# A change to a kernel

A Trainium2 kernel in Tile for eight cores. Each change is traced through the code before it is run; then its result is given, and at the end why.

## The inputs

From the reference program:

~~~python
kernel_name = 'mk_prb_d1_jaxref_r8_7e4c6c'
~~~

The reference program's inputs, by name, type and shape, before any split over the cores:

~~~text
L0_attn_hidden_states: bfloat16 [4, 1024, 128]
L0_attn_Wq: bfloat16 [1024, 128]
L0_attn_Wk: bfloat16 [1024, 128]
L0_attn_Wv: bfloat16 [1024, 128]
L0_attn_Wa: bfloat16 [16, 128]
L0_attn_ba: bfloat16 [16]
L0_attn_Wb: bfloat16 [16, 128]
L0_attn_bb: bfloat16 [16]
L0_attn_conv_q_w: bfloat16 [1024, 1, 4]
L0_attn_conv_q_b: bfloat16 [1024]
L0_attn_conv_k_w: bfloat16 [1024, 1, 4]
L0_attn_conv_k_b: bfloat16 [1024]
L0_attn_conv_v_w: bfloat16 [1024, 1, 4]
L0_attn_conv_v_b: bfloat16 [1024]
L0_attn_Wg: bfloat16 [1024, 128]
L0_attn_bg: bfloat16 [1024]
L0_attn_Wo: bfloat16 [128, 1024]
L0_ffn_gate_w: bfloat16 [128, 8]
L0_ffn_gate_b: bfloat16 [8]
L0_ffn_w1: bfloat16 [8, 128, 512]
L0_ffn_b1: bfloat16 [8, 512]
L0_ffn_w2: bfloat16 [8, 512, 128]
L0_ffn_b2: bfloat16 [8, 128]
~~~

## The kernel

This version passes the check below.

~~~python
from concourse import mybir
import concourse.bass as bass
from concourse.kernels.custom_comms.mesh import tile_mesh_allgather_device
F32 = mybir.dt.float32
BF = mybir.dt.bfloat16
ALU = mybir.AluOpType
ACTF = mybir.ActivationFunctionType
AX = mybir.AxisListType
GROUP = [list(range(8))]
NEG = -30000.0
def input_shard_spec():
    b = ("core_a", "core_b")
    spec = {"L0_attn_hidden_states": (b, None, None), "L0_attn_Wo": (None, "hbm")}
    for n in ("Wq", "Wk", "Wv", "Wa", "Wb", "Wg"):
        spec["L0_attn_" + n] = ("hbm", None)
    for n in ("conv_q_w", "conv_k_w", "conv_v_w"):
        spec["L0_attn_" + n] = ("hbm", None, None)
    for n in ("conv_q_b", "conv_k_b", "conv_v_b", "bg", "ba", "bb"):
        spec["L0_attn_" + n] = ("hbm",)
    spec["L0_ffn_w1"] = ("hbm", None, None)
    spec["L0_ffn_w2"] = ("hbm", None, None)
    spec["L0_ffn_b1"] = ("hbm", None)
    spec["L0_ffn_b2"] = ("hbm", None)
    return spec
def bc(ap, shape):
    return ap.to_broadcast(shape)
def kernel(tc, ins, outs):
    nc = tc.nc
    A = {k[8:]: v for k, v in ins.items() if k.startswith("L0_attn_")}
    M = {k[7:]: v for k, v in ins.items() if k.startswith("L0_ffn_")}
    out = outs[0]
    NT = 8
    pid = nc.vector.partition_id()
    import contextlib
    st = contextlib.ExitStack()
    with st:
        P = lambda name, bufs=1: st.enter_context(tc.sbuf_pool(name=name, bufs=bufs))
        cst = P("cst")
        per = P("per")
        wk = P("wk", 2)
        w1p = P("w1p", 1)
        dr = st.enter_context(tc.tile_pool(name="dr", bufs=1, space=bass.MemoryType.DRAM))
        ps = st.enter_context(tc.psum_pool(name="ps", bufs=1))
        NB = {"n": 3, "s": 3, "g": 2}
        def psum(shape, dt=F32, tag="g"):
            return ps.tile(shape, dt, name="ps_" + tag, tag=tag, bufs=NB[tag])
        V, S, G, T = nc.vector, nc.scalar, nc.gpsimd, nc.tensor
        x = per.tile([128, NT, 128], BF, name="x")
        nc.sync.dma_start(out=x[:], in_=A["hidden_states"][0].rearrange("(n p) d -> p n d", p=128))
        wrawt = per.tile([128, 4, 4, 128], BF, name="wrawt", tag="wraw")
        wraw = {}
        cw = {}
        for n in ("k", "v", "q"):
            cw[n] = per.tile([128, 4, 4], BF, name="cw" + n)
            (nc.scalar if n == "k" else nc.gpsimd).dma_start(out=cw[n][:], in_=A[f"conv_{n}_w"].rearrange("(t p) o k -> p t (o k)", p=128))
        for n in ("k", "v", "q", "g"):
            wraw[n] = wrawt[:, "kvqg".index(n)]
            eng = nc.sync if n in "vg" else nc.scalar
            eng.dma_start(out=wraw[n], in_=A["W" + n].rearrange("(t p) d -> p t d", p=128))
        ones = cst.tile([128, 512], BF, name="ones")
        V.memset(ones[:], 1.0)
        ident = cst.tile([128, 128], BF, name="ident")
        G.affine_select(ident[:], ones[:, 0:128], pattern=[[-1, 128]], compare_op=ALU.is_equal, fill=0.0, base=0, channel_multiplier=1)
        wab = per.tile([16, 128], BF, name="wab")
        nc.sync.dma_start(out=wab[0:8, :], in_=A["Wa"][:, :])
        nc.sync.dma_start(out=wab[8:16, :], in_=A["Wb"][:, :])
        bab = per.tile([1, 16], BF, name="bab")
        nc.sync.dma_start(out=bab[:, 0:8], in_=A["ba"][None, :])
        nc.sync.dma_start(out=bab[:, 8:16], in_=A["bb"][None, :])
        brow = per.tile([128, 2, 512], BF, name="brow")
        G.memset(brow[:], 0.0)
        nc.scalar.dma_start(out=brow[0:1, 0, :], in_=A["conv_k_b"][None, :])
        nc.scalar.dma_start(out=brow[0:1, 1, :], in_=A["conv_v_b"][None, :])
        gw = per.tile([128, 8], BF, name="gw")
        nc.sync.dma_start(out=gw[:], in_=M["gate_w"][:, :])
        gb = per.tile([1, 8], BF, name="gb")
        nc.sync.dma_start(out=gb[:], in_=M["gate_b"][None, :])
        wo = per.tile([128, 4, 128], BF, name="wo")
        nc.sync.dma_start(out=wo[:], in_=A["Wo"].rearrange("d (t c) -> d t c", c=128))
        bcol_b = per.tile([128, 2, 4], BF, name="bcol_b")
        nc.gpsimd.dma_start(out=bcol_b[:, 0, :], in_=A["conv_q_b"].rearrange("(t p) -> p t", p=128))
        nc.gpsimd.dma_start(out=bcol_b[:, 1, :], in_=A["bg"].rearrange("(t p) -> p t", p=128))
        mb1b = per.tile([128, 4, 4], BF, name="mb1b")
        nc.gpsimd.dma_start(out=mb1b[:], in_=M["b1"].rearrange("e (f p) -> p e f", p=128))
        mb2 = per.tile([4, 128], BF, name="mb2")
        nc.sync.dma_start(out=mb2[:], in_=M["b2"][:, :])
        mw = per.tile([128, 2, 2048], BF, name="mw", tag="mw")
        mw1 = mw[:, 0].rearrange("p (e f) -> p e f", e=4)
        mw2 = mw[:, 1].rearrange("p (e f d) -> p e f d", e=4, f=4)
        nc.sync.dma_start(out=mw1, in_=M["w1"].rearrange("e d f -> d e f"))
        nc.sync.dma_start(out=mw2, in_=M["w2"].rearrange("e (f p) d -> p e f d", p=128))
        blk = cst.tile([128, 128], BF, name="blk")
        G.memset(blk[:], 0.0)
        G.memset(blk[0:64, 0:64], 1.0)
        G.memset(blk[64:128, 64:128], 1.0)
        tri = cst.tile([128, 128], BF, name="tri")
        G.affine_select(tri[:], blk[:], pattern=[[1, 128]], compare_op=ALU.is_ge, fill=0.0, base=0, channel_multiplier=-1)
        strl = cst.tile([128, 128], BF, name="strl")
        G.affine_select(strl[:], blk[:], pattern=[[-1, 128]], compare_op=ALU.is_gt, fill=0.0, base=0, channel_multiplier=1)
        negm = cst.tile([128, 512], BF, name="negm")
        for i in range(4):
            G.tensor_scalar(negm[:, i * 128:(i + 1) * 128], tri[:], -NEG, NEG, ALU.mult, ALU.add)
        act = {"cls": None, "prev": [], "cur": []}
        def tab(cls, bi):
            if act["cls"] != cls:
                act["prev"], act["cur"], act["cls"] = act["cur"], [], cls
            for p in act["prev"]:
                tc.add_manual_dep(bi.ins, p.ins.name, mybir.DependencyInfo(mybir.DependencyClass.NoSync, mybir.DependencyReason.DATA), reason="act table phase")
            act["cur"].append(bi)
            return bi
        def rsqrt(dst, src, shape, nm):
            y = wk.tile(shape, F32, name="rs_y" + nm, bufs=1)
            t = wk.tile(shape, F32, name="rs_t" + nm, bufs=1)
            V.tensor_scalar(y[:].bitcast(mybir.dt.int32), src.bitcast(mybir.dt.int32), -0.5, 1597463007.0, ALU.mult, ALU.add)
            for it in range(3):
                V.tensor_tensor(t[:], y[:], y[:], ALU.mult)
                V.tensor_tensor(t[:], t[:], src, ALU.mult)
                V.tensor_scalar(t[:], t[:], -0.5, 1.5, ALU.mult, ALU.add)
                V.tensor_tensor(dst if it == 2 else y[:], y[:], t[:], ALU.mult)
        stats = wk.tile([128, NT, 6], F32, name="stats")
        mv = per.tile([128, NT, 2], F32, name="mv")
        for n in range(NT):
            V.bn_stats(stats[:, n, :], x[:, n, :])
            V.bn_aggr(mv[:, n, :], stats[:, n, :])
        rstd = per.tile([128, NT], F32, name="rstd")
        vpe = wk.tile([128, NT], F32, name="vpe")
        V.tensor_scalar(vpe[:], mv[:, :, 1], 1e-5, None, ALU.add)
        rsqrt(rstd[:], vpe[:], [128, NT], "l")
        xn = per.tile([128, NT, 128], BF, name="xn", tag="xn")
        xnT = per.tile([128, 3 + 1024], BF, name="xnT")
        V.memset(xnT[:, 0:3], 0.0)
        xT = per.tile([128, 1024], BF, name="xT", tag="xn")
        for hf in range(2):
            pt = psum([128, 4, 128], BF, "s")
            for n4 in range(4):
                n = hf * 4 + n4
                V.tensor_scalar(xn[:, n, :], x[:, n, :], mv[:, n, 0:1], rstd[:, n:n + 1], ALU.subtract, ALU.mult)
                T.transpose(pt[:, n4, :], xn[:, n, :], ident[:])
            V.tensor_copy(xnT[:, 3 + hf * 512:3 + hf * 512 + 512], pt[:].rearrange("p a b -> p (a b)"))
        wabT = per.tile([128, 16], BF, name="wabT")
        pt = psum([128, 16], BF, "g")
        T.transpose(pt[:], wab[:], ident[0:16, 0:16])
        V.tensor_copy(wabT[:], pt[:])
        pz = psum([128, NT, 16], F32, "g")
        for n in range(NT):
            T.matmul(pz[:, n, :], lhsT=xnT[:, 3 + n * 128:3 + (n + 1) * 128], rhs=wabT[:], start=(n == 0), stop=False, skip_group_check=True)
            T.matmul(pz[:, n, :], lhsT=ones[0:1, 0:128], rhs=bab[:], start=False, stop=True, skip_group_check=True)
        sp = per.tile([128, NT, 16], F32, name="sp")
        z = wk.tile([128, NT, 16], F32, name="z")
        V.tensor_scalar(z[:], pz[:], -1.0, None, ALU.mult)
        az = wk.tile([128, NT, 16], F32, name="az")
        S.activation(az[:], z[:], ACTF.Abs)
        tab("e0", S.activation(az[:], az[:], ACTF.Exp, scale=-1.0))
        tab("l0", S.activation(az[:], az[:], ACTF.Ln, bias=1.0))
        V.tensor_scalar(z[:], z[:], 0.0, None, ALU.max)
        V.tensor_tensor(sp[:], z[:], az[:], ALU.add)
        la = per.tile([128, NT, 8], BF, name="la")
        V.tensor_scalar(la[:], sp[:, :, 0:8], -1.0, None, ALU.mult)
        WTt = per.tile([128, 3, 4, 4, 128], BF, name="WTt", tag="wtt")
        WT = {}
        k_ = 0
        for n in ("k", "v", "q"):
            WT[n] = WTt[:, "kvq".index(n)]
            for ct in range(4):
                dg = wk.tile([128, 4, 128], BF, name="dg", tag="GB", bufs=4)
                (V if n != "q" else G).tensor_tensor(dg[:], bc(ident[:, None, :], [128, 4, 128]), bc(cw[n][:, ct, :, None], [128, 4, 128]), ALU.mult)
                pw = psum([128, 4, 128], F32, "n")
                T.matmul(pw[:], lhsT=wraw[n][:, ct, :], rhs=dg[:], start=True, stop=True)
                if n == "v" and ct % 2:
                    V.tensor_copy(WT[n][:, :, ct, :], pw[:])
                else:
                    S.copy(WT[n][:, :, ct, :], pw[:])
                k_ += 1
        bcol = per.tile([128, 2, 4], F32, name="bcol")
        G.tensor_copy(bcol[:], bcol_b[:])
        mb1 = per.tile([128, 4, 4], F32, name="mb1")
        G.tensor_copy(mb1[:], mb1b[:])
        pg = psum([128, 2, 64], F32, "g")
        T.matmul(pg[:, 0, :], lhsT=tri[:], rhs=la[:].rearrange("p n h -> p (n h)"), start=True, stop=True)
        T.matmul(pg[:, 1, :], lhsT=strl[:], rhs=la[:].rearrange("p n h -> p (n h)"), start=True, stop=True)
        gam = per.tile([128, 2, NT, 8], F32, name="gam")
        tab("e1", S.activation(gam[:].rearrange("p a n h -> p a (n h)"), pg[:], ACTF.Exp))
        sqb = per.tile([128, NT, 8], F32, name="sqb")
        tab("e1", S.activation(sqb[:], sp[:, :, 8:16], ACTF.Exp, scale=-0.5))
        Kr = per.tile([128, NT, 512], BF, name="Kr")
        Vr = per.tile([128, NT, 512], BF, name="Vr")
        KQT = per.tile([128, 2, 4, 1024], BF, name="KQT")
        GT = per.tile([128, 4, 1024], BF, name="GT", tag="gt")
        yg = GT
        Krv = Kr[:].rearrange("p n (h d) -> p n h d", h=8)
        Vrv = Vr[:].rearrange("p n (h d) -> p n h d", h=8)
        ss = per.tile([128, NT, 8], F32, name="ss")
        rho = per.tile([128, NT, 8], F32, name="rho")
        xy = per.tile([128, 2, NT, 8], F32, name="xy")
        NH = 4
        Hbs = [per.tile([128, 4, 128], BF, name=f"Hb{i}") for i in range(NH)]
        Tec = per.tile([128, 32, 64], BF, name="Tec")
        TTec = per.tile([128, 32, 64], BF, name="TTec")
        TTe = per.tile([128, 32, 128], BF, name="TTe", tag="tte")
        Xf = [per.tile([128, 8, 128], BF, name=f"Xf{i}") for i in range(2)]
        X2f = [per.tile([128, 8, 128], BF, name=f"X2f{i}") for i in range(2)]
        TT2f = [per.tile([128, 8, 128], BF, name=f"TT2f{i}") for i in range(3)]
        AIT = per.tile([128, 32, 128], BF, name="AIT")
        PTs = [per.tile([128, 32, 128], BF, name="PT0", tag="pt0"), None]
        Es, GBs, tl, W2 = {}, {}, {}, {}
        def proj_kv(n):
            for j, w in enumerate(("k", "v")):
                pk = psum([128, 512], F32, "n")
                for k in range(4):
                    T.matmul(pk[:], lhsT=xnT[:, n * 128 + k:n * 128 + k + 128], rhs=WT[w][:, k, :, :], start=(k == 0), stop=False)
                T.matmul(pk[:], lhsT=ones[:, 0:128], rhs=brow[:, j, :], start=False, stop=True)
                tab("s0", S.activation((Kr, Vr)[j][:, n, :], pk[:], ACTF.Silu))
                if j == 0:
                    ksq = wk.tile([128, 512], BF, name="ksq")
                    G.tensor_tensor(ksq[:], Kr[:, n], Kr[:, n], ALU.mult)
                    V.tensor_reduce(ss[:, n], ksq[:].rearrange("p (h d) -> p h d", h=8), AX.X, ALU.add)
                yield
        def proj_q(hf):
            for ct in range(4):
                pq = psum([128, 512], F32, "n")
                for k in range(4):
                    T.matmul(pq[:], lhsT=WT["q"][:, k, ct, :], rhs=xnT[:, hf * 512 + k:hf * 512 + k + 512], start=(k == 0), stop=(k == 3))
                tab("s0", S.activation(KQT[:, 1, ct, hf * 512:hf * 512 + 512], pq[:], ACTF.Silu, bias=bcol[:, 0, ct:ct + 1]))
                yield
        def proj_g():
            for ct in range(4):
                for hf in range(2):
                    pq = psum([128, 512], F32, "n")
                    T.matmul(pq[:], lhsT=WgT[:, ct, :], rhs=xnT[:, 3 + hf * 512:3 + hf * 512 + 512], start=True, stop=True)
                    tab("s0", S.activation(GT[:, ct, hf * 512:hf * 512 + 512], pq[:], ACTF.Silu, bias=bcol[:, 1, ct:ct + 1]))
                    yield
        def rhos(n):
            V.tensor_scalar(ss[:, n], ss[:, n], 1e-24, None, ALU.max)
            rsqrt(rho[:, n], ss[:, n], [128, 8], "k")
            V.tensor_tensor(rho[:, n], rho[:, n], sqb[:, n], ALU.mult)
            scale(V, Krv[:, n], Krv[:, n], rho[:, n])
            scale(V, Vrv[:, n], Vrv[:, n], sqb[:, n])
            yield
        def scale(eng, dst, src, sc):
            eng.tensor_tensor(dst, src, bc(sc[:, :, None], [128, 8, 64]), ALU.mult)
        def sumsq(which, n, sq):
            pq = psum([128, 8, 64], F32, "g")
            for h in range(8):
                T.matmul(pq[:, h, :], lhsT=Es[n][:, h, :], rhs=sq[:, h, :], start=(h == 0), stop=True, skip_group_check=True)
            V.tensor_reduce(xy[:, which, n, :], pq[:], AX.X, ALU.max)
        def prepE(n, cls):
            le = wk.tile([128, 8, 128], BF, name="le", bufs=2)
            (V if n in (1, 3) else G).tensor_tensor(le[:], bc(tri[:, None, :], [128, 8, 128]), bc(la[:, n, :, None], [128, 8, 128]), ALU.mult)
            if n < 6:
                E = wk.tile([128, 8, 128], BF, name="E", bufs=5)
            else:
                E = wtb[:, 32 + (n - 6) * 8:40 + (n - 6) * 8, :]
            Es[n] = E
            for i in range(2):
                pe = psum([128, 512], F32, "g")
                T.matmul(pe[:], lhsT=strl[:], rhs=le[:, i * 4:i * 4 + 4, :], start=True, stop=False)
                T.matmul(pe[:], lhsT=ident[:], rhs=negm[:], start=False, stop=True)
                tab(cls, S.activation(E[:, i * 4:i * 4 + 4, :].rearrange("p a b -> p (a b)"), pe[:], ACTF.Exp))
            yield
            lx = wk.tile([128, 8, 64], BF, name="lx", bufs=1)
            G.tensor_copy(lx[:], bc(la[:, n, :, None], [128, 8, 64]))
            pb = psum([128, 4, 128], F32, "g")
            for hp in range(4):
                T.matmul(pb[:, hp, :], lhsT=lx[:, 2 * hp:2 * hp + 2, :].rearrange("p r d -> p (r d)"), rhs=tri[:], start=True, stop=True)
            GBs[n] = wk.tile([128, 4, 128], BF, name="GB", tag="GB", bufs=4)
            tab(cls, S.activation(GBs[n][:], pb[:], ACTF.Exp))
            yield
        def prepK(n, tg):
            t0 = n * 128
            g0 = (n % 4) * 8
            E, PT = Es[n], PTs[n // 4]
            pt = psum([128, 4, 128], BF, tg)
            for hp in range(4):
                T.transpose(pt[:, hp, :], Kr[:, n, hp * 128:hp * 128 + 128], ident[:])
            S.copy(KQT[:, 0, :, t0:t0 + 128], pt[:])
            yield
            for j, dst in enumerate((AIT, PT)):
                for par in range(2):
                    rows = slice(par * 64, par * 64 + 64)
                    pm = psum([128, 4, 128], F32, tg)
                    for hp in range(4):
                        T.matmul(pm[:, hp, :], lhsT=KQT[rows, 0, hp, t0:t0 + 128], rhs=KQT[rows, j, hp, t0:t0 + 128], start=True, stop=True)
                    V.tensor_tensor(dst[:, g0 + par:g0 + 8:2, :], pm[:], E[:, par:8:2, :], ALU.mult)
                    yield
                if j == 0:
                    G.affine_select(AIT[:, g0:g0 + 8, :], AIT[:, g0:g0 + 8, :], pattern=[[0, 8], [-1, 128]], compare_op=ALU.not_equal, fill=1.0, base=0, channel_multiplier=1)
        def prepL(n):
            t0 = n * 128
            ksq = wk.tile([128, 8, 64], BF, name="ksq")
            V.tensor_tensor(ksq[:], Krv[:, n], Krv[:, n], ALU.mult)
            sumsq(1, n, ksq)
            yield
            KG = wk.tile([128, 8, 64], BF, name="KG", bufs=4)
            Kt = wk.tile([128, 8, 64], BF, name="Kt", bufs=4)
            tl[n] = (KG, Kt)
            scale(G, KG[:], Krv[:, n], gam[:, 0, n])
            scale(G, Kt[:], Krv[:, n], gam[:, 1, n])
            V.tensor_tensor(KQT[:, 0, :, t0:t0 + 128], KQT[:, 1, :, t0:t0 + 128], GBs[n][:], ALU.mult)
            yield
        def t16(b):
            cpt = wk.tile([128, 32, 32], BF, name="cpt", tag="cT", bufs=1)
            for q in range(4):
                r = slice(q * 32, q * 32 + 32)
                V.tensor_copy(cpt[r, :, :], AIT[r, :, q * 32:q * 32 + 32])
            yield
            Ad = wk.tile([128, 33, 32], BF, name="Ad", tag="AT", bufs=1)
            V.transpose(Ad[:, 0:32, :], cpt[:].rearrange("p g t -> p t g"))
            yield
            Td = wk.tile([128, 33, 32], BF, name="Td", bufs=1)
            Tf = Td[:].rearrange("p a b -> p (a b)")
            G.memset(Td[:], 0.0)
            G.memset(Tf[:, 0:1024:33], 1.0)
            def diag16(t):
                return t[:].rearrange("p a b -> p (a b)").rearrange("p (b x) -> p b x", b=2)[:, :, 0:512].rearrange("p b (t s) -> p b t s", s=32)
            Tv, Av = diag16(Td), diag16(Ad)
            for r in range(15):
                m, w = 15 - r, r + 1
                tmp = wk.tile([128, 2, 15, 16], BF, name="tmp", bufs=2)
                V.tensor_tensor(tmp[:, :, 0:m, 0:w], bc(Av[:, :, r + 1:16, r:r + 1], [128, 2, m, w]), bc(Tv[:, :, r:r + 1, 0:w], [128, 2, m, w]), ALU.mult)
                V.tensor_tensor(Tv[:, :, r + 1:16, 0:w], Tv[:, :, r + 1:16, 0:w], tmp[:, :, 0:m, 0:w], ALU.subtract)
                if r % 2:
                    yield
            Tc = wk.tile([128, 32, 32], BF, name="Tc", tag="cT", bufs=1)
            TTc = wk.tile([128, 32, 32], BF, name="TTc", tag="AT", bufs=1)
            V.transpose(Tc[:].rearrange("p g s -> p s g"), Td[:, 0:32, :].rearrange("p t s -> p s t"))
            yield
            V.transpose(TTc[:].rearrange("p g t -> p t g"), Td[:, 0:32, :])
            yield
            for q in range(4):
                r = slice(q * 32, q * 32 + 32)
                cc_ = (q % 2) * 32
                V.tensor_copy(Tec[r, :, cc_:cc_ + 32], Tc[r, :, :])
                (S.copy if q % 2 else G.tensor_copy)(TTe[r, :, q * 32:q * 32 + 32], TTc[r, :, :])
            for q in range(4):
                r = slice(q * 32, q * 32 + 32)
                cc_ = (q % 2) * 32
                (S.copy if q % 2 else G.tensor_copy)(TTec[r, :, cc_:cc_ + 32], TTc[r, :, :])
            yield
        def newton(n):
            KG = tl[n][0]
            g0 = (n % 4) * 8
            Xc = wk.tile([128, 8, 64], BF, name="Xc", bufs=2)
            T1 = wk.tile([128, 8, 64], BF, name="T1c", bufs=2)
            TT1 = wk.tile([128, 8, 64], BF, name="TT1c", bufs=2)
            X, X2, TT2 = Xf[n % 2], X2f[n % 2], TT2f[n % 3]
            def mm(lhs, rhs):
                pp = psum([128, 8, 64], F32, "n")
                for g in range(8):
                    T.matmul(pp[:, g, :], lhsT=lhs[:, g, :], rhs=rhs[:, g, :], start=True, stop=True)
                return pp
            i2 = bc(ident2[:, None, :], [128, 8, 64])
            a, tec, ttec, tte = AIT[:, g0:g0 + 8], Tec[:, g0:g0 + 8], TTec[:, g0:g0 + 8], TTe[:, g0:g0 + 8]
            lo, hi = slice(0, 64), slice(64, 128)
            pp = mm(a, tec)
            V.tensor_tensor(Xc[:], i2, pp[:], ALU.subtract)
            yield
            for q in (lo, hi):
                G.tensor_copy(X[q, :, q], Xc[q])
            pp = mm(tte, Xc)
            S.copy(T1[:], pp[:])
            yield
            pp = mm(a, T1)
            for q in (lo, hi):
                V.tensor_tensor(X2[q, :, q], bc(ident2[q, None, :], [64, 8, 64]), pp[q], ALU.subtract)
            pp = mm(X, ttec)
            S.copy(TT1[:], pp[:])
            yield
            pp = mm(X2, TT1)
            for q in (lo, hi):
                S.copy(TT2[q, :, q], pp[q])
            yield
            pw = psum([128, 4, 128], F32, "n")
            for par in range(2):
                for hp in range(4):
                    T.matmul(pw[par * 64:par * 64 + 64, hp, :], lhsT=KG[:, 2 * hp + par, :], rhs=TT2[:, 2 * hp + par, :], start=(hp == 0), stop=True, skip_group_check=True)
            WKT = wk.tile([128, 4, 128], BF, name="WKT", bufs=4)
            S.activation(WKT[:], pw[:], ACTF.Copy, scale=-1.0)
            W2[n] = (WKT, TT2)
            yield
        def pair(ap):
            return ap.rearrange("p (h r) d -> p h (r d)", r=2)
        def scan(n):
            WKT, TT2 = W2[n]
            Kt, GB, PT = tl[n][1], GBs[n], PTs[n // 4]
            g0 = (n % 4) * 8
            t0 = n * 128
            U = wk.tile([128, 8, 64], BF, name="U", bufs=2)
            pu = psum([128, 8, 64], F32, "s")
            for h in range(8):
                T.matmul(pu[:, h, :], lhsT=TT2[:, h, :], rhs=Vrv[:, n, h, :], start=(h == 0), stop=False, skip_group_check=True)
            po = None
            first = True
            for cp in range(2):
                c = 2 * n + cp
                H0, H1 = Hbs[c % NH], Hbs[(c + 1) % NH]
                rows = slice(cp * 64, cp * 64 + 64)
                if c < 15:
                    dgm = wk.tile([128, 4, 128], BF, name="dgm", bufs=3)
                    G.tensor_tensor(dgm[:], bc(ident[:, None, :], [128, 4, 128]), bc(GB[:, :, cp * 64 + 63:cp * 64 + 64], [128, 4, 128]), ALU.mult)
                for hp in range(4):
                    T.matmul(pair(pu[rows])[:, hp, :], lhsT=WKT[:, hp, cp * 64:cp * 64 + 64], rhs=H0[:, hp, :], start=False, stop=True, skip_group_check=True)
                V.tensor_copy(U[rows, 0:4, :], pu[rows, 0:4, :])
                S.copy(U[rows, 4:8, :], pu[rows, 4:8, :])
                yield
                if c < 15:
                    ph = psum([128, 4, 128], F32, "s")
                    for hp in range(4):
                        T.matmul(ph[:, hp, :], lhsT=dgm[:, hp, :], rhs=H0[:, hp, :], start=(hp == 0), stop=False, skip_group_check=True)
                    for hp in range(4):
                        T.matmul(ph[:, hp, :], lhsT=pair(Kt[rows])[:, hp], rhs=pair(U[rows])[:, hp], start=False, stop=True, skip_group_check=True)
                    V.tensor_copy(H1[0:64, :, 0:64], ph[0:64, :, 0:64])
                    S.copy(H1[64:128, :, 64:128], ph[64:128, :, 64:128])
                if po is None:
                    po = psum([128, 4, 128], F32, "s")
                for hp in range(4):
                    T.matmul(po[:, hp, cp * 64:cp * 64 + 64], lhsT=H0[:, hp, :], rhs=KQT[:, 0, hp, t0 + cp * 64:t0 + cp * 64 + 64], start=first, stop=False, skip_group_check=True)
                    first = False
                yield
            usq = wk.tile([128, 8, 64], BF, name="usq", bufs=1)
            S.activation(usq[:], pu[:], ACTF.Square)
            for hp in range(4):
                for par in range(2):
                    T.matmul(po[par * 64:par * 64 + 64, hp, :], lhsT=U[:, 2 * hp + par, :], rhs=PT[:, g0 + 2 * hp + par, :], start=False, stop=True, skip_group_check=True)
            V.tensor_tensor(yg[:, :, t0:t0 + 128], po[:], GT[:, :, t0:t0 + 128], ALU.mult)
            sumsq(0, n, usq)
            yield
        def sequential():
            for ct in range(4):
                for hf in range(2):
                    pq = psum([128, 512], F32, "g")
                    T.matmul(pq[:], lhsT=WgT[:, ct, :], rhs=xnT[:, 3 + hf * 512:3 + hf * 512 + 512], start=True, stop=True)
                    S.activation(GT[:, ct, hf * 512:hf * 512 + 512], pq[:], ACTF.Silu, bias=bcol[:, 1, ct:ct + 1])
            qd = dr.tile([1024, 512], BF, name="qd")
            kd = dr.tile([1024, 512], BF, name="kd")
            ad = dr.tile([1024, 8], F32, name="ad")
            aa = wk.tile([128, NT, 8], F32, name="aa", tag="sxy", bufs=1)
            S.activation(aa[:], sp[:, :, 0:8], ACTF.Exp, scale=-1.0)
            nc.sync.dma_start(out=ad[:, :].rearrange("(n p) h -> p n h", p=128), in_=aa[:])
            VT = KQT[:, 0]
            for n in range(NT):
                pt = psum([128, 4, 128], BF, "g")
                for hp in range(4):
                    T.transpose(pt[:, hp, :], KQT[:, 1, hp, n * 128:n * 128 + 128], ident[:])
                qs = wk.tile([128, 512], BF, name="qs", tag="ksq")
                V.tensor_copy(qs[:], pt[:].rearrange("p a b -> p (a b)"))
                nc.sync.dma_start(out=qd[n * 128:n * 128 + 128, :], in_=qs[:])
                nc.sync.dma_start(out=kd[n * 128:n * 128 + 128, :], in_=Kr[:, n, :])
                pt = psum([128, 4, 128], BF, "g")
                for hp in range(4):
                    T.transpose(pt[:, hp, :], Vr[:, n, hp * 128:hp * 128 + 128], ident[:])
                V.tensor_copy(VT[:, :, n * 128:n * 128 + 128], pt[:])
            f1 = wk.tile([128, 2, 4, 64], F32, name="f1", tag="T1", bufs=1)
            st_, w = f1[:, 0], f1[:, 1]
            V.memset(f1[:], 0.0)
            with tc.For_i(0, 1024, 1) as t:
                kq = wk.tile([128, 2, 4, 64], BF, name="kq", tag="ksq")
                ab = wk.tile([128, 4], F32, name="ab", tag="ab", bufs=1)
                uu = wk.tile([128, 3, 4], F32, name="uu", tag="uu", bufs=1)
                for par in range(2):
                    r = slice(par * 64, par * 64 + 64)
                    for j, d in enumerate((kd, qd)):
                        nc.sync.dma_start(out=kq[r, j], in_=bc(d[bass.ds(t, 1), :].rearrange("o (h r d) -> o r h d", r=2, d=64)[:, par], [64, 4, 64]))
                    nc.sync.dma_start(out=ab[r, :], in_=bc(ad[bass.ds(t, 1), :].rearrange("o (h r) -> o r h", r=2)[:, par], [64, 4]))
                V.tensor_tensor(w, st_, kq[:, 0], ALU.mult)
                V.tensor_reduce(uu[:, 0], w, AX.X, ALU.add)
                V.tensor_tensor(uu[:, 0], uu[:, 0], ab[:], ALU.mult)
                V.tensor_tensor(uu[:, 1], VT[:, :, bass.ds(t, 1)].rearrange("p h o -> p (h o)"), uu[:, 0], ALU.subtract)
                V.tensor_tensor(st_, st_, bc(ab[:, :, None], [128, 4, 64]), ALU.mult)
                V.tensor_tensor(w, kq[:, 0], bc(uu[:, 1, :, None], [128, 4, 64]), ALU.mult)
                V.tensor_tensor(st_, st_, w, ALU.add)
                V.tensor_scalar(st_, st_, -5.0, 5.0, ALU.max, ALU.min)
                V.tensor_tensor(w, st_, kq[:, 1], ALU.mult)
                V.tensor_reduce(uu[:, 2], w, AX.X, ALU.add)
                V.tensor_tensor(yg[:, :, bass.ds(t, 1)], uu[:, 2, :, None], GT[:, :, bass.ds(t, 1)], ALU.mult)
        def drive(*gs):
            gs = [g if isinstance(g, tuple) else (g, 1) for g in gs]
            while gs:
                keep_ = []
                for g, k in gs:
                    alive = True
                    for _ in range(k):
                        if next(g, g) is g:
                            alive = False
                            break
                    if alive:
                        keep_.append((g, k))
                gs = keep_
        def chain(*gs):
            for g in gs:
                yield from (g() if callable(g) else g)
        def call(f, *a):
            f(*a)
            yield
        drive(chain(*[prepE(n, "e1") for n in range(4)]))
        ident2 = cst.tile([128, 64], F32, name="ident2")
        for q in (0, 64):
            G.tensor_scalar(ident2[q:q + 64, :], ident[q:q + 64, q:q + 64], 2.0, None, ALU.mult)
        utri = cst.tile([128, 128], BF, name="utri")
        G.affine_select(utri[:], ones[:, 0:128], pattern=[[1, 128]], compare_op=ALU.is_ge, fill=0.0, base=0, channel_multiplier=-1)
        srow = cst.tile([128, 2, 128], F32, name="srow")
        for i in range(2):
            G.affine_select(srow[:, i, :], ones[:, 0:128], pattern=[[0, 128]], compare_op=ALU.is_equal, fill=0.0, base=-(i * 64 + 63), channel_multiplier=1)
        ctab = cst.tile([128, 8, 10], F32, name="ctab")
        G.memset(ctab[:], 0.0)
        for b in range(1, 4):
            for r in range(0, 2 * b, 2):
                G.memset(ctab[:, 2 * b:2 * b + 2, r:r + 1], 1.0)
        for p in range(8):
            G.memset(ctab[:, p:p + 1, 8 + p % 2:9 + p % 2], 1.0)
        for i in range(NH):
            G.memset(Hbs[i][:], 0.0)
        for tz in [TTe, Tec, TTec] + Xf + X2f + TT2f:
            G.memset(tz[:].bitcast(F32), 0.0)
        kv = [proj_kv(n) for n in range(8)]
        drive(chain(kv[0], rhos(0), kv[1], proj_q(0), rhos(1)))
        drive(chain(kv[2], prepK(0, "s"), rhos(2), kv[3], prepK(1, "s"), rhos(3), prepK(2, "s"), prepK(3, "s")))
        WgT = per.tile([128, 4, 128], BF, name="WgT")
        WoT = per.tile([128, 4, 128], BF, name="WoT")
        pt = psum([128, 8, 128], BF, "g")
        for ct in range(4):
            T.transpose(pt[:, ct, :], wraw["g"][:, ct, :], ident[:])
            T.transpose(pt[:, 4 + ct, :], wo[:, ct, :], ident[:])
        V.tensor_copy(WgT[:], pt[:, 0:4, :])
        V.tensor_copy(WoT[:], pt[:, 4:8, :])
        csel = cst.tile([128, 10], F32, name="csel")
        V.tensor_copy(csel[:], ctab[:, bass.ds(pid, 1), :].rearrange("p a b -> p (a b)"))
        for hf in range(2):
            pt = psum([128, 4, 128], BF, "g")
            for n4 in range(4):
                T.transpose(pt[:, n4, :], x[:, hf * 4 + n4, :], ident[:])
            V.tensor_copy(xT[:, hf * 512:hf * 512 + 512], pt[:].rearrange("p a b -> p (a b)"))
        drive((t16(0), 2), chain(*[g for n in range(4, 8) for g in (kv[n], rhos(n))], proj_q(1), proj_g()))
        drive(chain(*[prepL(n) for n in range(1)]))
        wtb = per.tile([128, 48, 128], BF, name="wtb", tag="wtt")
        PTs[1] = wtb[:, 0:32, :]
        wl = per.tile([128, NT, 4], F32, name="wl")
        wlT = per.tile([4, NT, 128], BF, name="wlT")
        acc = per.tile([128, NT, 128], F32, name="acc", tag="wraw")
        G.tensor_scalar(acc[:], x[:], 0.5, None, ALU.mult)
        def moe(hf, e):
            hT = wk.tile([128, 4, 512], BF, name="hT", bufs=1)
            for f in range(4):
                pf = psum([128, 512], F32, "g")
                T.matmul(pf[:], lhsT=mw1[:, e, f * 128:(f + 1) * 128], rhs=xnT[:, 3 + hf * 512:3 + hf * 512 + 512], start=True, stop=True)
                S.activation(hT[:, f, :], pf[:], ACTF.Relu, bias=mb1[:, e, f:f + 1])
                if f == 1:
                    yield
            yield
            po = psum([128, 4, 128], F32, "g")
            for t4 in range(4):
                for f in range(4):
                    T.matmul(po[:, t4, :], lhsT=hT[:, f, t4 * 128:(t4 + 1) * 128], rhs=mw2[:, e, f, :], start=(f == 0 and t4 == 0), stop=(f == 3), skip_group_check=True)
            for t4 in range(4):
                n = hf * 4 + t4
                V.scalar_tensor_tensor(acc[:, n, :], po[:, t4, :], wl[:, n, e:e + 1], acc[:, n, :], ALU.mult, ALU.add)
            yield
        def outproj(dst, n0, nn):
            po = psum([128, 4, 128], F32, "g")
            first = True
            for t4 in range(nn):
                n = n0 + t4
                T.matmul(po[:, t4, :], lhsT=wlT[:, n, :], rhs=mb2[:], start=first, stop=False, skip_group_check=True)
                first = False
                for hp in range(4):
                    T.matmul(po[:, t4, :], lhsT=yg[:, hp, n * 128:(n + 1) * 128], rhs=WoT[:, hp, :], start=False, stop=(hp == 3), skip_group_check=True)
            V.tensor_tensor(dst, po[:, 0:nn, :], acc[:, n0:n0 + nn, :], ALU.add)
        def exchange(part, every):
            tile_mesh_allgather_device(tc, every[:], part[:].rearrange("p n d -> p (n d)"), "R p f -> S p R f", replica_groups=GROUP)
        def finish(every, n0, nn):
            ev = every[:].rearrange("p (b h) (n d) -> p b h n d", h=2, d=128)
            for b in range(0, 4, 2):
                V.tensor_tensor(res[:, b:b + 2, n0:n0 + nn], ev[:, b:b + 2, 0], ev[:, b:b + 2, 1], ALU.add)
                for b_ in (b, b + 1):
                    (nc.sync, nc.scalar)[b_ % 2].dma_start(out=out[b_, n0 * 128:(n0 + nn) * 128].rearrange("(n p) d -> p n d", p=128), in_=res[:, b_, n0:n0 + nn])
        drive(newton(0))
        drive(chain(*[prepL(n) for n in range(1, 2)]))
        def routing():
            plg = psum([128, NT, 8], F32, "g")
            for n in range(NT):
                T.matmul(plg[:, n, :], lhsT=xT[:, n * 128:(n + 1) * 128], rhs=gw[:], start=(n == 0), stop=True, skip_group_check=True)
            pcs = psum([128, 2, 8], F32, "g")
            T.matmul(pcs[:, 0, :], lhsT=ones[:, 0:128], rhs=gw[:], start=True, stop=True, skip_group_check=True)
            T.matmul(pcs[:, 1, :], lhsT=ones[0:1, 0:128], rhs=gb[:], start=False, stop=True, skip_group_check=True)
            csb = wk.tile([128, 2, 8], F32, name="csb")
            V.tensor_copy(csb[:], pcs[:])
            lg = per.tile([128, NT, 8], F32, name="lg")
            t8 = wk.tile([128, NT, 8], F32, name="t8")
            V.tensor_tensor(t8[:], bc(mv[:, :, 0:1], [128, NT, 8]), bc(csb[:, 0:1, :], [128, NT, 8]), ALU.mult)
            V.tensor_tensor(lg[:], plg[:], t8[:], ALU.subtract)
            V.tensor_tensor(lg[:], lg[:], bc(rstd[:, :, None], [128, NT, 8]), ALU.mult)
            V.tensor_tensor(lg[:], lg[:], bc(csb[:, 1:2, :], [128, NT, 8]), ALU.add)
            mx = per.tile([128, NT, 8], F32, name="mx")
            for n in range(NT):
                V.max(mx[:, n, :], lg[:, n, :])
            sel = per.tile([128, NT, 8], BF, name="sel")
            V.tensor_tensor(sel[:], lg[:], bc(mx[:, :, 1:2], [128, NT, 8]), ALU.is_ge)
            pr = psum([128, NT + 1, 8], F32, "g")
            T.matmul(pr[:, 0:NT, :], lhsT=utri[:], rhs=sel[:], start=True, stop=False, skip_group_check=True)
            for m in range(NT):
                T.matmul(pr[:, m + 1:NT + 1, :], lhsT=ones[:, 0:128], rhs=bc(sel[:, m:m + 1, :], [128, NT - m, 8]), start=False, stop=(m == NT - 1), skip_group_check=True)
            rk = per.tile([128, NT + 1, 8], F32, name="rk")
            V.tensor_copy(rk[:], pr[:])
            cnt = per.tile([128, 8], F32, name="cnt")
            V.tensor_copy(cnt[:], rk[:, NT, :])
            call = per.tile([128, 8, 8], F32, name="call")
            tile_mesh_allgather_device(tc, call[:], cnt[:], "R p f -> S p R f", replica_groups=GROUP)
            pre = wk.tile([128, 8, 8], F32, name="pre")
            V.tensor_tensor(pre[:], call[:], bc(csel[:, 0:8, None], [128, 8, 8]), ALU.mult)
            pfx = wk.tile([128, 8], F32, name="pfx")
            V.tensor_reduce(pfx[:], pre[:].rearrange("p r e -> p e r"), AX.X, ALU.add)
            V.tensor_tensor(rk[:, 0:NT, :], rk[:, 0:NT, :], bc(pfx[:, None, :], [128, NT, 8]), ALU.add)
            keep = wk.tile([128, NT, 8], F32, name="keep")
            V.tensor_scalar(keep[:], rk[:, 0:NT, :], 640.0, None, ALU.is_le)
            V.tensor_tensor(keep[:], keep[:], sel[:], ALU.mult)
            ex = wk.tile([128, NT, 8], F32, name="ex")
            V.tensor_tensor(ex[:], lg[:], bc(mx[:, :, 0:1], [128, NT, 8]), ALU.subtract)
            tab("e2", S.activation(ex[:], ex[:], ACTF.Exp))
            den = wk.tile([128, NT], F32, name="den")
            V.tensor_tensor(den[:], mx[:, :, 1], mx[:, :, 0], ALU.subtract)
            tab("e2", S.activation(den[:], den[:], ACTF.Exp))
            V.tensor_scalar(den[:], den[:], 1.0, None, ALU.add)
            V.reciprocal(den[:], den[:])
            V.tensor_tensor(ex[:], ex[:], keep[:], ALU.mult)
            V.tensor_tensor(ex[:], ex[:], bc(den[:, :, None], [128, NT, 8]), ALU.mult)
            wl2 = wk.tile([128, NT, 4], F32, name="wl2")
            V.tensor_scalar(wl[:], ex[:, :, 0:4], csel[:, 8:9], None, ALU.mult)
            V.tensor_scalar(wl2[:], ex[:, :, 4:8], csel[:, 9:10], None, ALU.mult)
            V.tensor_tensor(wl[:], wl[:], wl2[:], ALU.add)
            wlb = per.tile([128, NT, 4], BF, name="wlb")
            V.tensor_copy(wlb[:], wl[:])
            pt = psum([4, NT, 128], BF, "g")
            for n in range(NT):
                T.transpose(pt[:, n, :], wlb[:, n, :], ident[:])
            V.tensor_copy(wlT[:], pt[:])
            yield
        drive(chain(*[(lambda n=n: scan(n)) for n in range(4)]),
              (chain(*[g for n in range(1, 4) for g in ((lambda n=n: newton(n)), (lambda n=n: prepL(n + 1) if n < 3 else iter(())), prepE(n + 3, "e2"))], prepE(7, "e2"),
                     *[prepK(n, "g") for n in range(4, 8)], t16(1)), 3),
              chain(routing(), *[moe(0, e) for e in range(4)]))
        drive(chain(*[prepL(n) for n in range(4, 8)]))
        drive((lambda: newton(4))())
        part0 = per.tile([128, 4, 128], BF, name="part0")
        part1 = per.tile([128, 3, 128], BF, name="part1")
        part2 = per.tile([128, 1, 128], BF, name="part2")
        ev0 = per.tile([128, 8, 512], BF, name="ev0", tag="pt0")
        evx = per.tile([128, 4096], BF, name="evx", tag="tte")
        ev1 = evx[:, 0:3072].rearrange("p (r f) -> p r f", r=8)
        ev2 = evx[:, 3072:4096].rearrange("p (r f) -> p r f", r=8)
        def send(part, ev, n0, nn):
            outproj(part[:], n0, nn)
            exchange(part, ev)
        def recv(ev, n0, nn):
            finish(ev, n0, nn)
        def early():
            send(part0, ev0, 0, 4)
            yield
        drive(chain(*[(lambda n=n: scan(n)) for n in range(4, 7)]),
              (chain(*[(lambda n=n: newton(n)) for n in range(5, 8)]), 1),
              chain(early(), *[moe(1, e) for e in range(4)]))
        res = per.tile([128, 4, NT, 128], BF, name="res", tag="mw")
        drive((lambda: scan(7))(), call(send, part1, ev1, 4, 3), call(recv, ev0, 0, 4))
        send(part2, ev2, 7, 1)
        recv(ev1, 4, 3)
        recv(ev2, 7, 1)
        pse = psum([128, 2, 128], F32, "g")
        pga = psum([128, 2, 64], F32, "g")
        for i in range(2):
            T.matmul(pga[:, i, :], lhsT=srow[:, i, :], rhs=gam[:, 0].rearrange("p n h -> p (n h)"), start=(i == 0), stop=True, skip_group_check=True)
            T.matmul(pse[:, i, :], lhsT=srow[:, i, :], rhs=xy[:].rearrange("p a n h -> p (a n h)"), start=(i == 0), stop=True, skip_group_check=True)
        gend = wk.tile([128, 2, 8, 17], F32, name="gend", bufs=1)
        xend = wk.tile([128, 2, 8, 17], F32, name="xend", bufs=1)
        car = wk.tile([128, 2, 8, 17], F32, name="car", bufs=1)
        V.memset(gend[:, :, :, 0:1], 0.0)
        V.memset(xend[:, :, :, 0:1], 0.0)
        for i in range(2):
            for a in range(2):
                V.tensor_copy(gend[:, a, :, 1 + i:17:2], pga[:, i, :].rearrange("p (n h) -> p h n", h=8))
                V.tensor_copy(xend[:, a, :, 1 + i:17:2], pse[:, i, a * 64:a * 64 + 64].rearrange("p (n h) -> p h n", h=8))
        V.tensor_tensor_scan(car[:].rearrange("p a h c -> p (a h c)"), gend[:].rearrange("p a h c -> p (a h c)"), xend[:].rearrange("p a h c -> p (a h c)"), 0.0, ALU.mult, ALU.add)
        sxy = wk.tile([128, 2, NT, 8], F32, name="sxy", bufs=1)
        for i in range(2):
            r = slice(i * 64, i * 64 + 64)
            for a in range(2):
                V.tensor_tensor(sxy[r, a], car[r, a, :, i:16:2].rearrange("p h n -> p n h"), gam[r, 0], ALU.mult)
        V.tensor_tensor(sxy[:], sxy[:], xy[:], ALU.add)
        okt = wk.tile([128, NT * 8], F32, name="okt", bufs=1)
        V.tensor_tensor(okt[:], sxy[:, 0].rearrange("p n h -> p (n h)"), sxy[:, 1].rearrange("p n h -> p (n h)"), ALU.mult)
        V.tensor_scalar(okt[:], okt[:], 4.95 * 4.95, None, ALU.is_le)
        okm = per.tile([128, 8], BF, name="okm", bufs=1)
        V.tensor_reduce(okm[:], okt[:].rearrange("p (n h) -> p h n", h=8), AX.X, ALU.min)
        okall = per.tile([128, 8, 8], BF, name="okall")
        tile_mesh_allgather_device(tc, okall[:], okm[:], "R p f -> S p R f", replica_groups=GROUP)
        okc = wk.tile([1, 1], F32, name="okc", bufs=1)
        pok = psum([1, 64], F32, "g")
        T.matmul(pok[:], lhsT=ones[:, 0:1], rhs=okall[:].rearrange("p a b -> p (a b)"), start=True, stop=True)
        V.tensor_reduce(okc[:], pok[:], AX.X, ALU.add)
        oki = wk.tile([1, 1], mybir.dt.int32, name="oki", bufs=1)
        V.tensor_copy(oki[:], okc[:])
        nok = nc.values_load(oki[0:1, 0:1], min_val=0, max_val=8192)
        with tc.If(nok < 8192):
            sequential()
            for a_ in ((part0, ev0, 0, 4), (part1, ev1, 4, 3), (part2, ev2, 7, 1)):
                send(*a_)
                recv(*a_[1:])
~~~

## The check

Each version is built for the chip and then run in the instruction-level simulator with its race detector on. The run must end, and the outputs must be finite and agree with the reference within bounds. A version can fail by a data race, a semaphore race, a deadlock, NaN or inf, wrong values, a read of memory that it has not written, or a refusal by the build. The simulator fills memory that was never written with NaN and refuses most reads of bytes that still belong to an earlier tile. Tile gives a tile its slot at its first write; tiles of one tag take their slots in the order in which the code first writes them, while other ready work may be reordered; a deadlock over slots is found when the kernel is built.

## Change 1, to the kernel above

~~~diff
--- before.py
+++ after.py
@@ -108,6 +108,11 @@
                 tc.add_manual_dep(bi.ins, p.ins.name, mybir.DependencyInfo(mybir.DependencyClass.NoSync, mybir.DependencyReason.DATA), reason="act table phase")
             act["cur"].append(bi)
             return bi
+        gates = {}
+        def gate(key, bi):
+            if key in gates:
+                tc.add_manual_dep(bi.ins, gates[key].ins.name, mybir.DependencyInfo(mybir.DependencyClass.NoSync, mybir.DependencyReason.DATA), reason="order on one engine")
+            return bi
         def rsqrt(dst, src, shape, nm):
             y = wk.tile(shape, F32, name="rs_y" + nm, bufs=1)
             t = wk.tile(shape, F32, name="rs_t" + nm, bufs=1)
@@ -163,7 +168,7 @@
             WT[n] = WTt[:, "kvq".index(n)]
             for ct in range(4):
                 dg = wk.tile([128, 4, 128], BF, name="dg", tag="GB", bufs=4)
-                (V if n != "q" else G).tensor_tensor(dg[:], bc(ident[:, None, :], [128, 4, 128]), bc(cw[n][:, ct, :, None], [128, 4, 128]), ALU.mult)
+                V.tensor_tensor(dg[:], bc(ident[:, None, :], [128, 4, 128]), bc(cw[n][:, ct, :, None], [128, 4, 128]), ALU.mult)
                 pw = psum([128, 4, 128], F32, "n")
                 T.matmul(pw[:], lhsT=wraw[n][:, ct, :], rhs=dg[:], start=True, stop=True)
                 if n == "v" and ct % 2:
@@ -212,8 +217,13 @@
                 tab("s0", S.activation((Kr, Vr)[j][:, n, :], pk[:], ACTF.Silu))
                 if j == 0:
                     ksq = wk.tile([128, 512], BF, name="ksq")
-                    G.tensor_tensor(ksq[:], Kr[:, n], Kr[:, n], ALU.mult)
-                    V.tensor_reduce(ss[:, n], ksq[:].rearrange("p (h d) -> p h d", h=8), AX.X, ALU.add)
+                    if n < 4:
+                        S.activation(ksq[:], Kr[:, n], ACTF.Square)
+                    else:
+                        G.tensor_tensor(ksq[:], Kr[:, n], Kr[:, n], ALU.mult)
+                    red = V.tensor_reduce(ss[:, n], ksq[:].rearrange("p (h d) -> p h d", h=8), AX.X, ALU.add)
+                    if n >= 4:
+                        gate("t0", red)
                 yield
         def proj_q(hf):
             for ct in range(4):
@@ -234,10 +244,9 @@
             rsqrt(rho[:, n], ss[:, n], [128, 8], "k")
             V.tensor_tensor(rho[:, n], rho[:, n], sqb[:, n], ALU.mult)
             scale(V, Krv[:, n], Krv[:, n], rho[:, n])
-            scale(V, Vrv[:, n], Vrv[:, n], sqb[:, n])
             yield
         def scale(eng, dst, src, sc):
-            eng.tensor_tensor(dst, src, bc(sc[:, :, None], [128, 8, 64]), ALU.mult)
+            return eng.tensor_tensor(dst, src, bc(sc[:, :, None], [128, 8, 64]), ALU.mult)
         def sumsq(which, n, sq):
             pq = psum([128, 8, 64], F32, "g")
             for h in range(8):
@@ -287,15 +296,16 @@
         def prepL(n):
             t0 = n * 128
             ksq = wk.tile([128, 8, 64], BF, name="ksq")
-            V.tensor_tensor(ksq[:], Krv[:, n], Krv[:, n], ALU.mult)
+            gate(("t0", "t1")[n // 4], V.tensor_tensor(ksq[:], Krv[:, n], Krv[:, n], ALU.mult))
             sumsq(1, n, ksq)
             yield
             KG = wk.tile([128, 8, 64], BF, name="KG", bufs=4)
             Kt = wk.tile([128, 8, 64], BF, name="Kt", bufs=4)
             tl[n] = (KG, Kt)
             scale(G, KG[:], Krv[:, n], gam[:, 0, n])
+            gate(("t0", "t1")[n // 4], scale(V, Vrv[:, n], Vrv[:, n], sqb[:, n]))
             scale(G, Kt[:], Krv[:, n], gam[:, 1, n])
-            V.tensor_tensor(KQT[:, 0, :, t0:t0 + 128], KQT[:, 1, :, t0:t0 + 128], GBs[n][:], ALU.mult)
+            gate(("t0", "t1")[n // 4], V.tensor_tensor(KQT[:, 0, :, t0:t0 + 128], KQT[:, 1, :, t0:t0 + 128], GBs[n][:], ALU.mult))
             yield
         def t16(b):
             cpt = wk.tile([128, 32, 32], BF, name="cpt", tag="cT", bufs=1)
@@ -329,7 +339,7 @@
             for q in range(4):
                 r = slice(q * 32, q * 32 + 32)
                 cc_ = (q % 2) * 32
-                V.tensor_copy(Tec[r, :, cc_:cc_ + 32], Tc[r, :, :])
+                gates[f"t{b}"] = V.tensor_copy(Tec[r, :, cc_:cc_ + 32], Tc[r, :, :])
                 (S.copy if q % 2 else G.tensor_copy)(TTe[r, :, q * 32:q * 32 + 32], TTc[r, :, :])
             for q in range(4):
                 r = slice(q * 32, q * 32 + 32)
@@ -510,7 +520,7 @@
         for i in range(NH):
             G.memset(Hbs[i][:], 0.0)
         for tz in [TTe, Tec, TTec] + Xf + X2f + TT2f:
-            G.memset(tz[:].bitcast(F32), 0.0)
+            V.memset(tz[:].bitcast(F32), 0.0)
         kv = [proj_kv(n) for n in range(8)]
         drive(chain(kv[0], rhos(0), kv[1], proj_q(0), rhos(1)))
         drive(chain(kv[2], prepK(0, "s"), rhos(2), kv[3], prepK(1, "s"), rhos(3), prepK(2, "s"), prepK(3, "s")))
@@ -529,14 +539,15 @@
             for n4 in range(4):
                 T.transpose(pt[:, n4, :], x[:, hf * 4 + n4, :], ident[:])
             V.tensor_copy(xT[:, hf * 512:hf * 512 + 512], pt[:].rearrange("p a b -> p (a b)"))
-        drive((t16(0), 2), chain(*[g for n in range(4, 8) for g in (kv[n], rhos(n))], proj_q(1), proj_g()))
+        drive(t16(0))
+        drive(chain(*[g for n in range(4, 8) for g in (kv[n], rhos(n))], proj_q(1), proj_g()))
         drive(chain(*[prepL(n) for n in range(1)]))
         wtb = per.tile([128, 48, 128], BF, name="wtb", tag="wtt")
         PTs[1] = wtb[:, 0:32, :]
         wl = per.tile([128, NT, 4], F32, name="wl")
         wlT = per.tile([4, NT, 128], BF, name="wlT")
         acc = per.tile([128, NT, 128], F32, name="acc", tag="wraw")
-        G.tensor_scalar(acc[:], x[:], 0.5, None, ALU.mult)
+        gate("t0", V.tensor_scalar(acc[:], x[:], 0.5, None, ALU.mult))
         def moe(hf, e):
             hT = wk.tile([128, 4, 512], BF, name="hT", bufs=1)
             for f in range(4):
@@ -582,10 +593,10 @@
             T.matmul(pcs[:, 0, :], lhsT=ones[:, 0:128], rhs=gw[:], start=True, stop=True, skip_group_check=True)
             T.matmul(pcs[:, 1, :], lhsT=ones[0:1, 0:128], rhs=gb[:], start=False, stop=True, skip_group_check=True)
             csb = wk.tile([128, 2, 8], F32, name="csb")
-            V.tensor_copy(csb[:], pcs[:])
+            gate("t0", V.tensor_copy(csb[:], pcs[:]))
             lg = per.tile([128, NT, 8], F32, name="lg")
             t8 = wk.tile([128, NT, 8], F32, name="t8")
-            V.tensor_tensor(t8[:], bc(mv[:, :, 0:1], [128, NT, 8]), bc(csb[:, 0:1, :], [128, NT, 8]), ALU.mult)
+            gate("t0", V.tensor_tensor(t8[:], bc(mv[:, :, 0:1], [128, NT, 8]), bc(csb[:, 0:1, :], [128, NT, 8]), ALU.mult))
             V.tensor_tensor(lg[:], plg[:], t8[:], ALU.subtract)
             V.tensor_tensor(lg[:], lg[:], bc(rstd[:, :, None], [128, NT, 8]), ALU.mult)
             V.tensor_tensor(lg[:], lg[:], bc(csb[:, 1:2, :], [128, NT, 8]), ALU.add)
@@ -634,9 +645,10 @@
             V.tensor_copy(wlT[:], pt[:])
             yield
         drive(chain(*[(lambda n=n: scan(n)) for n in range(4)]),
-              (chain(*[g for n in range(1, 4) for g in ((lambda n=n: newton(n)), (lambda n=n: prepL(n + 1) if n < 3 else iter(())), prepE(n + 3, "e2"))], prepE(7, "e2"),
-                     *[prepK(n, "g") for n in range(4, 8)], t16(1)), 3),
-              chain(routing(), *[moe(0, e) for e in range(4)]))
+              (chain(*[g for n in range(1, 4) for g in ((lambda n=n: newton(n)), (lambda n=n: prepL(n + 1) if n < 3 else iter(())))], *[prepE(n, "e2") for n in range(4, 8)],
+                     *[prepK(n, "g") for n in range(4, 8)], t16(1)), 4),
+              (routing(), 1))
+        drive(chain(*[moe(0, e) for e in range(4)]))
         drive(chain(*[prepL(n) for n in range(4, 8)]))
         drive((lambda: newton(4))())
         part0 = per.tile([128, 4, 128], BF, name="part0")
~~~

### Trace

**Step 1. The hunks in order.**
- `gate(key, bi)` and the dict `gates` are new. They add a NoSync edge to a stored instruction.
- `dg` (tag "GB", 4 slots) is now always made on V.
- In `proj_kv`, `ksq` for n < 4 is `S.activation(..., ACTF.Square)`. The reduce is gated on "t0" for n >= 4.
- `rhos` loses the scaling of `Vrv`, and `scale` now returns its instruction.
- `prepL` gains the `Vrv` scaling on V and gates three V operations.
- `t16` stores its `Tec` copy in `gates[f"t{b}"]`.
- Zeroing of `TTe, Tec, TTec, Xf, X2f, TT2f` moves from G to V.
- `t16(0)` is driven alone, before `kv[4]` to `kv[7]`.
- `acc` is made on V and gated.
- Two routing operations are gated.
- The first scan drive now runs `prepE(4..7)` after all newtons, with weight 4 instead of 3. `moe(0, e)` moves behind the drive.

**Step 2. Can a gate point forward or across engines?** The stored instruction is `V.tensor_copy(Tec[r, ...` , finally that of q = 3. Every gated call is also on V: the reduce, the `ksq` product, both scales and products in `prepL`, `acc`, `csb` and `t8`. A NoSync edge therefore only orders one queue. "t0" is set inside `drive(t16(0))`, which is traced before `kv[4]`, `prepL(0)`, `acc` and routing. "t1" is set by `t16(1)` in the scan drive, and `prepL(4)` comes after that drive. Every edge points backwards in code order.

**Step 3. Can a gate close a cycle through slots?** `t16(0)` would have to wait on something that a gated operation releases. Its tags are "cT", "AT", `Td` and `tmp`. No gated operation touches them, and t16 uses no PSUM. Its inputs are `AIT` rows from `prepK(0..3)`, already traced, and `Tec/TTe/TTec` zeroed before that. No cycle arises. Routing holds both "g" slots with `plg` and `pcs` until gated `csb` and the later `lg`, but t16 needs neither slot.

**Step 4. Is `Vr` scaled exactly once before each reader?** Readers are `rhs=Vrv[:, n, h, :]` in `scan(n)` and the transpose in `sequential()`. `prepL(0)` and `prepL(1)` are driven before the scans. In the drive, newton has 5 yields and prepL 2, so the chain is newton(1) steps 1–5, prepL(2) 6–7, newton(2) 8–12, prepL(3) 13–14, newton(3) 15–19. At four steps a round prepL(2) is in round 2 and prepL(3) in round 4. `scan(n)` has 5 yields, so scan(2) begins in round 11 and scan(3) in round 16. `prepL(4..7)` precedes scans 4–7. `newton` reads no `Vr`. `rho` still takes `sqb` in `rhos`, so the K side is unchanged. One multiplication for each n, always earlier in code than the read.

**Step 5. Are Python-time names present?** `scan(1)` starts in round 6 and needs `W2[1]`, set at step 5 in round 2. `scan(2)` needs `W2[2]` from step 12 in round 3. `scan(3)` needs `W2[3]` from step 19 in round 5. `newton(3)` needs `tl[3]`, set at step 14. `prepK(4)` at step 28 needs `Es[4]` from step 20 and `PTs[1]`, set before the drive. All exist.

**Step 6. Does newton(3) overwrite what scan(0) still needs?** It writes `TT2f[0]` at step 18, round 5. scan(0) reads that buffer only in its first part, in round 1. The write comes later in code, so it waits on the read. `prepK(4..7)` rewrites `AIT` from step 28, after the last `AIT` read at step 17. `t16(1)` starts at step 48, after every read of `Tec` and `TTe`.

**Step 7. Does tag "E" (5 slots) block?** E(4) at step 20 takes the fifth slot. E(5) at step 22, round 6, needs E(0). Its last reader is `sumsq(0, 0, usq)` in scan(0)'s fifth part, round 5, traced earlier. E(6) and E(7) live in `wtb`. That closes.

**Step 8. Does tag "GB" (4 slots) block?** GB(4) is step 21, round 6; the last `dgm` read of GB(0) is in round 3. GB(5) is step 23, round 6, but scan(1) reads GB(1) again in round 8. GB(6) (step 25) and GB(7) (step 27), round 7, wait on `dgm` reads in rounds 13 and 18. These waits point at later code, so the release must be reachable while `pb(6)` and `pb(7)` may hold both "g" slots.

The fourth `dgm`, (1,1), needs only the first released, by `ph` of scan(0). The sixth, (2,1), needs `ph` of scan(1) cp 0. The eighth, (3,1), needs `ph` of scan(2) cp 0.

**Step 9. Can that `ph` be reached without a new "g" slot?** Tag "s" goes pu0, ph, po0, ph, pu1, ph, po1, ph, pu2, ph. po1 is released by the `yg` product. pu1 is released by usq(1), whose single slot needs `sumsq(0, 0)`, placed in "g" order in round 5, before step 21. usq(2), which would need `sumsq(0, 1)` behind `pb(7)`, is not required for ph of scan(2) cp 0. `U` has 2 slots; U(2) needs only scan(0)'s `po` matmuls. WKT(2) and TT2(2) come from newton(2), on tag "n". The H chain uses "s" only. So GB(5), GB(6) and GB(7) all unblock, and "g" then drains through `prepK(4..7)` to `sumsq(0, 1)`.

**Step 10. Does routing stall "g"?** Its four "g" tiles are first written in round 1, ahead of prepL(2). They wait on `xT`, `gw`, the gated operations and one collective of `cnt`. None of those depends on later "g" work. The "e2" activations wait only on the "s0" phase, wholly traced before.

**Step 11. Does moving `moe(0, e)` break a user of `acc`?** `part0` takes `acc[:, 0:4]` in `early()`, traced after the new drive. `wl` and `wlT` are written by routing beforehand. `acc` reuses tag "wraw", 4096 bytes on both sides. Its last readers, the `WgT` transposes, are earlier in code.

**Step 12. Are the moved operations legal?** V memsets over an fp32 view lie in SBUF with whole words. The `dg` product has SBUF inputs starting at partition 0. Square is an ordinary ScalarE function and writes bf16 to SBUF; it is outside `tab`, which costs at most a table switch, since the Trainium skill's ScalarE page says loads are placed before each activation that needs one. The `ksq` of n < 4 is still the square of unscaled `Kr`, which `rhos(n)` rescales only afterwards.

**Step 13. Weighing.** No fault was found in values, ordering or names. The riskiest point is the early GB(5..7) writes waiting on later scan reads while both "g" slots are held; it closes on `dgm` needing only `ph` of scan(2) cp 0, reachable through tag "s" and the finished `sumsq(0, 0)`. The remaining doubt is a slot deadlock at build. The forecast is a pass.

Verdict before the run: it passes the check (chance of passing: 85 in 100).

### Result

The version passed the check.

## Why change 1 passed

A near version deadlocked:

~~~text
concourse.bass_interp.DeadlockException: Deadlock detected!
Tile hT_2092 (needed by I-2095, InstActivation from kernel.py::556) is waiting for a slot of tag 'hT' (without tag= or offset=, a tile's tag is its name) of pool 'wk' (bufs=1); all of that tag's slots are held by hT_2085.
Tile ps_g_2099 (needed by I-2100, InstMatmult from kernel.py::555) is waiting for a slot of tag 'g' of pool 'ps' (bufs=2); all of that tag's slots are held by ps_g_2093, ps_g_2096.
Tile ksq_2257 (needed by I-2258, InstTensorTensor from kernel.py::299) is waiting for a slot of tag 'ksq' (without tag= or offset=, a tile's tag is its name) of pool 'wk' (bufs=2); all of that tag's slots are held by ksq_2221, ksq_2239.
[cut]
~~~

From that version to this one:

~~~diff
--- before.py
+++ after.py
@@ -649,6 +649,5 @@
                      *[prepK(n, "g") for n in range(4, 8)], t16(1)), 4),
               (routing(), 1))
-        drive(*[moe(0, e) for e in range(2)])
-        drive(*[moe(0, e) for e in range(2, 4)])
+        drive(chain(*[moe(0, e) for e in range(4)]))
         drive(chain(*[prepL(n) for n in range(4, 8)]))
         drive((lambda: newton(4))())
~~~

The easiest place to break was `hT = wk.tile([128, 4, 512], BF, name="hT", bufs=1)` together with the two "g" banks. `moe` yields at `if f == 1:`, with `hT` half written. The slot comes back only after all four f activations and the `po` matmuls.

`drive(chain(*[moe(0, e) for e in range(4)]))` finishes one expert before the next starts, so each `hT` can be completed and released before the next one's first write. Each `pf` is released by its own Relu.

The near version's `drive(*[moe(0, e) for e in range(2)])` alternates two experts. After expert 0's f = 0, 1, expert 1 first-writes `hT_2092`, which waits for `hT_2085`. Expert 1's two `pf` tiles are likely `ps_g_2093` and `ps_g_2096`: their Relus need `hT_2092`, so both banks stay held. Expert 0's f = 2 `pf`, likely `ps_g_2099`, then finds no bank, so `hT_2085` never ends. The `ksq_2257` line, from the product in `prepL`, is likely a consequence: its `sumsq` also needs "g".

The rule comes from the message and the check's description of slots: a slot returns only after all its tile's users, and tiles of a tag take slots in code order. The kernel before the change also chained the experts.

On a chip. No chip run of this version is shown, and a pass in the simulator leaves that open.

The trace in hindsight. The forecast was right. The trace's slot walk over "E", "GB", "s" and "g" (steps 7 to 10) holds, but the place the near run exposes was missed: step 11 checks the moved `moe(0, e)` only for `acc`, `wl` and `wlT`, not for `hT` and its `bufs=1`.

Step 2 is false in "both scales and products in prepL": three operations are gated there, the `ksq` product, the one `Vrv` scale and the `KQT` product; the `KG` and `Kt` scales are on G and ungated. Its conclusion stands. Two details of order are also off, without harm. In step 6, step 28 is only the transposes of `prepK(4)`, so the first rewrite of `AIT` is at step 29. In step 9, `sumsq(0, 1)` falls in round 10 ahead of step 37, so only `prepK(4)` and four of the five parts of `prepK(5)` precede it on "g", not all of `prepK(4..7)`. The pass settles step 13's doubt about a slot deadlock at build.

To carry over. When generators that yield midway are driven together instead of chained, check each tile that stays open across a yield against its `bufs`, along with the PSUM slots the second generator holds while it waits.
